# A change to a kernel

A Trainium2 kernel in raw Bass. Each change is traced through the code before it is run; then its result is given, and at the end why.

## The inputs

From the reference program:

~~~python
kernel_name = 'mk_hybrid_d1_jaxref_r8_11f4c0'
~~~

The reference program's inputs, by name, type and shape:

~~~text
L0_attn_a_x: float32 [1, 2048, 128]
L0_attn_a_qkv_w: float32 [384, 128]
L0_attn_a_qkv_b: float32 [384]
L0_attn_a_kn_g: float32 [8]
L0_attn_a_kn_b: float32 [8]
L0_attn_a_vn_g: float32 [8]
L0_attn_a_vn_b: float32 [8]
L0_attn_a_temperature: float32 [16, 1, 1]
L0_attn_a_attn_bias: float32 [16, 8, 8]
L0_attn_a_p1_w: float32 [128, 128]
L0_attn_a_p1_b: float32 [128]
L0_attn_a_p2_w: float32 [128, 128]
L0_attn_a_p2_b: float32 [128]
L0_attn_b_W_w: float32 [3072, 128]
L0_attn_b_W_b: float32 [3072]
L0_attn_b_out_w: float32 [128, 1024]
L0_attn_b_out_b: float32 [128]
L0_ffn_w_gate: int32 [384, 128]
L0_ffn_w_up: int32 [384, 128]
L0_ffn_w_down: int32 [128, 384]
~~~

## The kernel

This version passes the check below. Parts that the changes do not touch are left out, as marked.

~~~python
import math
from contextlib import ExitStack
import concourse.bass as bass
from concourse import mybir
F32 = mybir.dt.float32
F32R = mybir.dt.float32r
F16 = mybir.dt.float16
I32 = mybir.dt.int32
ALU = mybir.AluOpType
ACT = mybir.ActivationFunctionType
AX = mybir.AxisListType.X
P = 128
EPS = 1e-5
BLK = 512
DH = 64
HD = 8
VW = 2 * DH + 1
LAG = 3
RING = 4
# ... lines 20 to 51 left out
def block_program(nc, a):
    T = a["xT"].shape[1]
    C = P
    NT, NB = T // P, T // BLK
    H2 = a["wkq"].shape[0]
    NP = H2 // 2
    FH = a["wd"].shape[0] // P
    assert T == 2048 and a["xT"].shape[0] == C and H2 * DH == 1024 and FH == 3
    with ExitStack() as ctx:
        def sb(name, shape, dt=F32):
            return ctx.enter_context(nc.sbuf_tensor(name, shape, dt))
        def sem(name):
            return ctx.enter_context(nc.semaphore(name))
        ps = ctx.enter_context(nc.psum_tensor("ps", [P, 8, BLK], F32))
        s_ps = ps[:, 0:4, :].rearrange("p (r k) n -> p r k n", r=2)
        o_ps = ps[:, 4:6, :]
# ... lines 68 to 75 stand in the diff
        q1 = [sb(f"q1_{i}", [P, T], F32R) for i in range(2)]
        q2 = [sb(f"q2_{i}", [P, T], F32R) for i in range(2)]
        v_flat = sb("v_all", [P, H2 * NT * VW], F16)
        v_all = v_flat[:].rearrange("p (h t v) -> p h t v", h=H2, t=NT)
        v_head = [sb(f"v_head{i}", [P, NT, VW], F16) for i in range(2)]
        wkq = [sb(f"wkq{i}", [P, P]) for i in range(2)]
        bkq = [sb(f"bkq{i}", [P, 1]) for i in range(2)]
        wo = sb("wo_pair", [P, C])
        unscale = sb("unscale", [P, 1])
        p32 = sb("p32", [P, RING, 2 * BLK])
        p_hi = sb("p_hi", [P, RING, 2 * BLK], F16)
        p_lo = sb("p_lo", [P, RING, 2 * BLK], F16)
        maxes = sb("maxes", [P, NT, NB])
        row_max = sb("row_max", [P, NT])
        neg_max = sb("neg_max", [P, NT])
        shift = sb("shift", [NT, P], F32R)
        rden = sb("rden", [P, 2, 2])
        o_low = sb("o_low", [P, 2, 2, DH])
# ... lines 94 to 101 stand in the diff
        v_scale = sb("v_scale", [P, NP])
        wgu = sb("wgu", [P, 2 * FH, P])
        wd = sb("wd", [P, FH, P])
        room = v_flat[:].bitcast(F32)
        at = [0]
        def carve(n):
            at[0] += n
            assert at[0] <= room.shape[1]
            return room[:, at[0] - n:at[0]]
# ... lines 111 to 125 stand in the diff
        wv = p_hi[:].rearrange("p r n -> p (r n)").bitcast(F32)[:, 0:1024].rearrange("p (j c) -> p j c", c=C)
        wv_sq = p_hi[:].rearrange("p r n -> p (r n)").bitcast(F32)[:, 1024:2048].rearrange("p (j c) -> p j c", c=C)
        ints = p_lo[:].rearrange("p r n -> p (r n)").bitcast(I32)[:, 0:3 * FH * P].rearrange("p (j c) -> p j c", c=P)
# ... lines 129 to 155 stand in the diff
        kq_split = sem("kq_split")
        spread_hi = sem("spread_hi")
        spread_lo = [sem(f"spread_lo{i}") for i in range(2)]
        shift_ready, shift_in = sem("shift_ready"), sem("shift_in")
        neg_max_ready = sem("neg_max_ready")
        aux_done, aux_used = sem("aux_done"), sem("aux_used")
        scores_done, exp_done, hi_done = sem("scores_done"), sem("exp_done"), sem("hi_done")
        lo_pool, lo_dve = sem("lo_pool"), sem("lo_dve")
        pv_done, o_read, o_used = sem("pv_done"), sem("o_read"), sem("o_used")
        stored = sem("stored")
# ... lines 166 to 169 left out
        AUX_FIRST = NB + 4 * NT + 1
# ... lines 171 to 176 left out
            return sum(low_on_dve(q % PAIR, last) == dve for q in range(p + 1))
        LOW_PAIR = {dve: low_count(PAIR - 1, False, dve) for dve in (True, False)}
        block = ctx.enter_context(nc.Block())
        @block.sync
# ... lines 181 to 203 stand in the diff
                sp.dma_start(bkq[i][:], a["bkq"][bass.ds(n, 1), :].rearrange("o (m u) -> (o m) u", u=1)
                             ).then_inc(w_in[i], 16)
            def load_v(i, n):
                sp.dma_start(v_head[i][:].rearrange("p t v -> p (t v)"),
                             v_all[:, bass.ds(n, 1), :, :].rearrange("p o t v -> p (o t v)")).then_inc(v_in[i], 16)
            def load_wo(g):
                sp.dma_start(wo[:], a["woT"][bass.ds(g * P, P), :]).then_inc(wo_in, 16)
                sp.dma_start(unscale[:], v_unscale[:, bass.ds(g, 1)]).then_inc(wo_in, 16)
            def spread(i, n, half):
                cols = slice(half * T // 2, (half + 1) * T // 2)
                sp.wait_ge(kq_split, n * 2 + half + 1)
                sp.dma_start(f32(q1[i][0:DH, cols]), f32(k1[i][DH:P, cols])).then_inc(spread_hi, 16)
                sp.dma_start(f32(q1[i][DH:P, cols]), f32(k1[i][DH:P, cols])).then_inc(spread_hi, 16)
                sp.dma_start(f32(k2[i][DH:P, cols]), f32(k1[i][0:DH, cols])).then_inc(spread_hi, 16)
                sp.wait_ge(spread_hi, n * 96 + half * 48 + 48)
                sp.dma_start(f32(k1[i][DH:P, cols]), f32(q2[i][0:DH, cols])).then_inc(spread_lo[half], 16)
            def place_shift(i, n):
                sp.wait_ge(shift_ready, n + 1)
                for half in range(2):
                    sp.wait_ge(spread_lo[half], n * 16 + 16)
                sp.dma_start(f32(q2[i][0:1, :]).rearrange("o (t n) -> o t n", t=NT), f32(shift[:])).then_inc(shift_in, 16)
            load_w(0, 0)
            load_w(1, 1)
# ... lines 227 to 234 stand in the diff
            place_shift(0, 0)
            for half in range(2):
                spread(1, 1, half)
            def pair_moves(g, last):
# ... lines 239 to 243 left out
                for half in range(2):
                    spread(0, g * 2 + 2, half)
                load_w(1, g * 2 + 3)
                sp.wait_ge(pv_done, g * PAIR + HEAD)
                load_v(0, g * 2 + 2)
                place_shift(0, g * 2 + 2)
                for half in range(2):
                    spread(1, g * 2 + 3, half)
                sp.wait_ge(pv_done, g * PAIR + PAIR)
                load_v(1, g * 2 + 3)
                sp.wait_ge(aux_used, g * AUX_PAIR + aux_before(ROT + PAIR, False))
                load_wo(g + 1)
            with sp.Fori(0, NP - 1) as g:
                pair_moves(g, False)
            pair_moves(NP - 1, True)
            for b in range(NB):
                sp.wait_ge(x_new, 2 * NB + b + 1)
                sp.dma_start(a["out"][:, b * BLK:(b + 1) * BLK], xT[:, b * BLK:(b + 1) * BLK]).then_inc(stored, 16)
            sp.wait_ge(stored, 16 * NB)
        @block.tensor
        def _(pe):
            def cols(b):
                return slice(b * BLK, (b + 1) * BLK)
# ... lines 267 to 279 stand in the diff
                    pe.wait_ge(h_done, n * f + FH * (b + 1))
                    for j in range(FH):
                        last = pe.matmul(ps[:, b, :], wd[:, j, :], ff_h[:, (b % 2) * FH + j, :],
                                         start=(j == 0), stop=(j == FH - 1))
                    last.then_inc(down_done, 1)
                for i in range(n):
                    b, j = divmod(i, FH)
                    pe.wait_ge(normed, NB * k + (2 if i == 0 else NB))
                    if i >= 2:
                        pe.wait_ge(h_done, n * f + i - 1)
                    bank = 4 + 2 * (i % 2)
                    pe.matmul(ps[:, bank, :], wgu[:, j, :], xnT[:, cols(b)], start=True, stop=True)
                    pe.matmul(ps[:, bank + 1, :], wgu[:, FH + j, :], xnT[:, cols(b)], start=True, stop=True
                              ).then_inc(gu_done, 1)
# ... lines 294 to 307 stand in the diff
                pe.matmul(ps[:, b, :], wq, xnT[:, cols(b)], start=True, stop=True).then_inc(q_done, 1)
            pe.wait_ge(kv_moved, 4)
# ... lines 310 to 316 stand in the diff
            for t in range(NT):
                pe.wait_ge(kv_ready, t // 4 + 1)
                last = pe.matmul(ps[:, 4, 0:P], kv[:, t, 0:P], kv[:, t, P:2 * P], start=(t == 0), stop=(t == NT - 1))
            last.then_inc(kvprod_done, 1)
            pe.wait_ge(kv_bd_ready, 1)
            pe.wait_ge(wv_ready, 1)
            for s in range(NB + 2):
                if s < NB:
                    pe.wait_ge(q_moved, s + 1)
                    pe.matmul(ps[:, s, :], kv_bd, qT[:, cols(s)], start=True, stop=True).then_inc(att_done, 1)
                if 1 <= s <= NB:
                    pe.wait_ge(att_moved, s)
                    pe.matmul(ps[:, 3 + s, :], p1w, attT[:, cols(s - 1)], start=True, stop=True).then_inc(p1_done, 1)
                if s >= 2:
                    pe.wait_ge(gelu_done, s - 1)
                    pe.matmul(ps[:, s - 2, :], p2w, hT[:, cols(s - 2)], start=True, stop=True).then_inc(p2_done, 1)
            layernorm(1, lambda b: (x_new, b + 1))
            pe.wait_ge(ff_ready, 1)
            swiglu(0, 1)
            layernorm(2, lambda b: (x_new, NB + b + 1))
            def aux(job, bank):
                out = aux_ps[:, bank, :]
                kind, i = job[0], job[1]
                if kind == "proj":
                    return pe.matmul(out, wkq[i][:], xnT[:, cols(job[2])], start=True, stop=True)
                if kind == "max":
                    t, kb = max_operands(job[2])
                    return pe.matmul(out, q1[i][:, t * P:(t + 1) * P], k1[i][:, cols(kb)], start=True, stop=True)
                if kind == "shift":
                    return pe.transpose(out[0:NT, 0:P], neg_max[:], ident)
                if kind == "turn":
                    for t in range(4):
                        last = pe.transpose(out[:, t * P:(t + 1) * P], o_sb[:, 4 * i + t, :], ident)
                    return last
                return pe.matmul(out, wo[:], oT[:], start=True, stop=True)
            def scores(p, kt):
                i, (qb, kp) = p // HEAD % 2, divmod(p % HEAD, 8)
                k = slice((2 * kp + kt) * P, (2 * kp + kt + 1) * P)
                out = s_ps[:, p % 2, kt, :]
                pe.matmul(out, k1[i][:, k], q1[i][:, cols(qb)], start=True, stop=False)
                last = pe.matmul(out, k2[i][:, k], q2[i][:, cols(qb)], start=False, stop=True)
                if kt == 1:
                    last.then_inc(scores_done, 1)
            def times_v(p):
                i, v = p // HEAD % 2, p % HEAD
                for kt in range(2):
                    k = 2 * (v % 8) + kt
                    for t in range(4):
                        at0 = (t % 2) * VW
                        w = slice(kt * BLK + t * P, kt * BLK + (t + 1) * P)
                        pe.matmul(o_ps[:, t // 2, at0:at0 + VW], p_hi[:, p % RING, w], v_head[i][:, k, :],
                                  start=(k == 0 and t % 2 == 0), stop=False, skip_group_check=True)
                        last = pe.matmul(o_ps[:, t // 2, at0:at0 + DH + 1], p_lo[:, p % RING, w],
                                         v_head[i][:, k, 0:DH + 1], start=False, stop=(k == NT - 1),
                                         skip_group_check=True)
                last.then_inc(pv_done, 1)
            pe.wait_ge(normed, 3 * NB)
# ... lines 374 to 378 left out
            def first_max(n):
                if n == 0:
                    pe.wait_ge(spread_lo[0], 16)
                if n == 16:
# ... lines 383 to 400 stand in the diff
            def tick(g, p, last, first=False):
                c = g * PAIR + p
                n = g * 2 + p // HEAD
                jobs = first_jobs(p) if first else aux_jobs(p, last)
                done = aux_before(p, last, first)
                def side(k):
# ... lines 407 to 411 left out
                    for half in range(2):
                        if job[0] == "max" and job[2] == 16 * half:
                            pe.wait_ge(spread_lo[half], (n + 1) * 16 + 16)
# ... lines 415 to 420 left out
                    pe.wait_ge(aux_used, m if job[0] == "out" else m - 1)
                    aux(job, (done + k) % 2).then_inc(aux_done, 1)
                side(0)
                if not (last and p >= PAIR):
# ... lines 425 to 431 stand in the diff
                    side(1)
                    scores(p, 1)
                else:
                    side(1)
# ... lines 436 to 449 left out
            with pe.Fori(0, NP - 1) as g:
                for p in range(ROT, ROT + PAIR):
                    tick(g, p, False)
            for p in range(ROT, ROT + PAIR):
                tick(NP - 1, p, True)
            layernorm(3, lambda b: (aux_used, (NP - 1) * AUX_PAIR + aux_before(ROT + PAIR, True)))
# ... lines 456 to 484 stand in the diff
                    act.wait_ge(gu_done, n * f + i + 1)
                    if i >= 2:
                        act.wait_ge(h_done, n * f + i - 1)
                    nc.scalar.activation(ff_s[:, i % 2, :], ps[:, 4 + 2 * (i % 2), :], ACT.Silu).then_inc(silu_done, 1)
            act.wait_ge(v_summed, 1)
            nc.scalar.activation(v_norm[:], v_norm[:], ACT.Sqrt, scale=float(C)).then_inc(v_rooted, 1)
            layernorm(0)
            for u in range(4):
# ... lines 493 to 495 left out
                nc.scalar.activation(kv_sq[:, u % 2, :], kv[:, 4 * u:4 * u + 4, :].rearrange("p t n -> p (t n)"),
                                     ACT.Square).then_inc(kv_squared, 1)
                act.wait_ge(q_done, u + 1)
                nc.scalar.activation(qT[:, cols(u)], ps[:, u, :], ACT.Identity, bias=bq).then_inc(q_moved, 1)
                act.wait_ge(kv_summed, u + 1)
                nc.scalar.activation(kv_rstd[:, u, :], kv_rstd[:, u, :], ACT.Sqrt, bias=eps[:], scale=1.0 / HD
                                     ).then_inc(kv_rooted, 1)
            for b in range(NB):
                act.wait_ge(p1_done, b + 1)
                nc.scalar.activation(hT[:, cols(b)], ps[:, 4 + b, :], ACT.Gelu, bias=p1b).then_inc(gelu_done, 1)
# ... lines 506 to 517 stand in the diff
                act.wait_ge(scores_done, c + 1)
                if not (first and p < RING):
                    q = p - RING
                    owner = low_on_dve(q % PAIR, last)
                    act.wait_ge(lo_dve if owner else lo_pool, g * LOW_PAIR[owner] + low_count(q, last, owner))
                nc.scalar.activation(p32[:, p % RING, :], src, ACT.Exp, scale=DH ** -0.5).then_inc(exp_done, 1)
# ... lines 524 to 530 stand in the diff
                for p in range(ROT, ROT + PAIR):
                    tick(g, p, False)
            for p in range(ROT, PAIR):
                tick(NP - 1, p, True)
# ... lines 535 to 537 left out
        def _(dve):
            steps = {"n": 0, "g": None, "per": 0}
            def step_wait(k):
                steps["n"] += k
                dve.wait_ge(dve_step, steps["n"] if steps["g"] is None else steps["g"] * steps["per"] + steps["n"])
            def link(ins):
                ins.then_inc(dve_step, 1)
                step_wait(1)
            def cols(b):
# ... lines 547 to 555 stand in the diff
                def down(b):
                    dve.wait_ge(down_done, NB * f + b + 1)
                    nc.vector.tensor_tensor(xT[:, cols(b)], ps[:, b, :], xT[:, cols(b)], ALU.add
                                            ).then_inc(x_new, 1)
                for i in range(n):
                    b, j = divmod(i, FH)
# ... lines 562 to 564 left out
                    nc.vector.tensor_tensor(ff_h[:, (b % 2) * FH + j, :], ps[:, 5 + 2 * (i % 2), :], ff_s[:, i % 2, :],
                                            ALU.mult).then_inc(h_done, 1)
                    if j == 2 and b:
# ... lines 568 to 580 stand in the diff
            dve.wait_ge(v_rooted, 1)
            link(nc.vector.tensor_scalar(v_norm[:], v_norm[:], 1e-30, None, ALU.max))
            link(nc.vector.tensor_scalar(v_pow[:].bitcast(I32), v_norm[:].bitcast(I32), 0x7F800000, None,
                                         ALU.bitwise_and))
            nc.vector.tensor_scalar(v_unscale[:], v_pow[:], 1.0 / V_LIMIT, None, ALU.mult)
            link(nc.vector.reciprocal(v_scale[:], v_pow[:]))
# ... lines 587 to 602 stand in the diff
            link(nc.vector.tensor_scalar(temp, temp, 1.0 / T, None, ALU.mult))
            layernorm(0)
            def kv_move(u):
# ... lines 606 to 612 stand in the diff
            def kv_sum(u):
                dve.wait_ge(kv_squared, u + 1)
                nc.vector.tensor_reduce(kv_rstd[:, u, :], kv_sq[:, u % 2, :].rearrange("p (g d) -> p g d", d=HD),
                                        AX, ALU.add).then_inc(kv_summed, 1)
            def kv_norm(u):
                dve.wait_ge(kv_rooted, u + 1)
                link(nc.vector.reciprocal(kv_rstd[:, u, :], kv_rstd[:, u, :]))
# ... lines 620 to 629 stand in the diff
            kv_norm(0)
            kv_move(2)
            kv_move(3)
# ... lines 633 to 643 stand in the diff
            def att_move(b):
                dve.wait_ge(att_done, b + 1)
                nc.vector.tensor_tensor(attT[:, cols(b)], ps[:, b, :], xnT[:, cols(b)], ALU.add).then_inc(att_moved, 1)
            def a_out(b):
                link(nc.vector.tensor_tensor(xT[:, cols(b)], xT[:, cols(b)], xnT[:, cols(b)], ALU.add))
                dve.wait_ge(p2_done, b + 1)
                nc.vector.scalar_tensor_tensor(xT[:, cols(b)], ps[:, b, :], p2b, xT[:, cols(b)], ALU.add, ALU.add
# ... lines 651 to 658 left out
            link(nc.vector.tensor_scalar(xT[:], xT[:], y_bias[:], None, ALU.add))
            def take(job, bank, m, n):
                dve.wait_ge(aux_done, m + 1)
                src = aux_ps[:, bank, :]
                kind, i = job[0], job[1]
                if kind == "proj":
                    b = job[2]
                    link(nc.vector.tensor_scalar(k1[i][:, cols(b)], src, bkq[i][:], None, ALU.add))
                    if b % 2:
                        nc.vector.scalar_tensor_tensor(q2[i][:, cols(b)], src, bkq[i][:], f32(k1[i][:, cols(b)]),
                                                       ALU.add, ALU.subtract).then_inc(aux_used, 1)
                        dve.wait_ge(aux_used, m + 1)
                        dve.sem_inc(kq_split)
                    else:
                        nc.vector.scalar_tensor_tensor(q2[i][:, cols(b)], src, bkq[i][:], f32(k1[i][:, cols(b)]),
                                                       ALU.add, ALU.subtract).then_inc(aux_used, 1)
                elif kind == "max":
                    t, kb = max_operands(job[2])
                    ins = nc.vector.tensor_reduce(maxes[:, t, kb:kb + 1], src, AX, ALU.max).then_inc(aux_used, 1)
                    if job[2] == 4 * NT - 1:
                        dve.wait_ge(aux_used, m + 1)
                        link(nc.vector.tensor_reduce(row_max[:], maxes[:], AX, ALU.max))
                        nc.vector.tensor_scalar(neg_max[:], row_max[:], -1.0, P_SCALE * DH ** 0.5, ALU.mult, ALU.add
                                                ).then_inc(neg_max_ready, 1)
                elif kind == "shift":
                    if not (isinstance(n, int) and n < 0):
                        dve.wait_ge(shift_in, n * 16 + 16)
                    nc.vector.tensor_copy(shift[:], src[0:NT, 0:P]).then_inc(aux_used, 1)
                    dve.wait_ge(aux_used, m + 1)
                    dve.sem_inc(shift_ready)
                elif kind == "turn":
                    nc.vector.tensor_scalar(oT[:], src, unscale[:], None, ALU.mult).then_inc(aux_used, 1)
# ... lines 691 to 712 stand in the diff
                c = g * PAIR + p
                dve.wait_ge(hi_done, c + 1)
                if not (isinstance(c, int) and c < RING):
                    dve.wait_ge(pv_done, c - RING + 1)
                nc.vector.tensor_tensor(p_lo[:, p % RING, :], p32[:, p % RING, :], p_hi[:, p % RING, :], ALU.subtract
                                        ).then_inc(lo_dve, 1)
            def o_move(g, q):
                o4 = o_ps[:, :, 0:2 * VW].rearrange("p b (t v) -> p b t v", v=VW)
                qb, i = q // 8 % 4, q // HEAD % 2
                dst = o_sb[:, 4 * qb:4 * qb + 4, i * DH:(i + 1) * DH].rearrange("p (b t) d -> p b t d", b=2)
                dve.wait_ge(pv_done, g * PAIR + q + 1)
                nc.vector.tensor_copy(o_low[:], o4[:, :, :, DH + 1:VW]).then_inc(dve_step, 1)
                nc.vector.reciprocal(rden[:].unsqueeze(3), o4[:, :, :, DH:DH + 1]).then_inc(dve_step, 1)
                step_wait(1)
                nc.vector.tensor_tensor(o_low[:], o4[:, :, :, 0:DH], o_low[:], ALU.add).then_inc(o_read, 1)
                dve.wait_ge(o_read, g * 8 + q // 8 + 1)
                step_wait(1)
                nc.vector.tensor_tensor(dst, o_low[:], rden[:].unsqueeze(3).broadcast_to([P, 2, 2, DH]), ALU.mult
                                        ).then_inc(o_used, 1)
            def tick(g, p, last, first=False):
                jobs = first_jobs(p) if first else aux_jobs(p, last)
                done = aux_before(p, last, first)
                for k, job in enumerate(jobs):
                    m = done + k if first else g * AUX_PAIR + done + k
                    take(job, (done + k) % 2, m, g * 2 + p // HEAD)
# ... lines 738 to 745 left out
            with dve.Fori(0, NP - 1) as g:
# ... lines 747 to 750 left out
            steps["g"], steps["n"] = None, before + (NP - 1) * steps["per"]
            for p in range(ROT, ROT + PAIR):
                tick(NP - 1, p, True)
            layernorm(3)
# ... lines 755 to 766 stand in the diff
                c = g * PAIR + p
                pool.wait_ge(hi_done, c + 1)
                if not (first and p < RING):
                    pool.wait_ge(pv_done, c - RING + 1)
                nc.gpsimd.tensor_tensor(p_lo[:, p % RING, :], p32[:, p % RING, :], p_hi[:, p % RING, :], ALU.subtract
# ... lines 772 to 774 left out
            with pool.Fori(0, NP - 1) as g:
                for p in range(ROT, ROT + PAIR):
                    tick(g, p, False)
            for p in range(ROT, PAIR):
                tick(NP - 1, p, True)
def kernel(**inputs):
    import numpy as np
    import concourse.bacc as bacc
    from concourse.bass_utils import run_bass_kernel_spmd as run
    x = {k.replace("L0_", ""): np.asarray(v) for k, v in inputs.items()}
    C, T, H2, H = 128, x["attn_a_x"].shape[1], 16, 16
# ... lines 786 to 804 stand in the diff
    maps, args = {}, {}
    for name, v in arrays.items():
        v = np.ascontiguousarray(v)
        maps[f"in_{name}"] = v
        args[name] = nc.dram_tensor(f"in_{name}", v.shape, mybir.dt.from_np(v.dtype), kind="ExternalInput").ap()
    args["out"] = nc.dram_tensor("out_xT", (C, T), F32, kind="ExternalOutput").ap()
    block_program(nc, args)
    r = run(nc, [maps], core_ids=[0])
    return np.ascontiguousarray(np.asarray(r.results[0]["out_xT"]).T).reshape(1, T, C)
~~~

## The check

Each version is built for the chip and then run in the instruction-level simulator with its race detector on. The run must end, and the outputs must be finite and agree with the reference within bounds. A version can fail by a data race, a semaphore race, a deadlock, NaN or inf, wrong values, a read of memory that it has not written, or a refusal by the build. The simulator fills memory that was never written with NaN and refuses most reads of bytes that still belong to an earlier tile. The race detector takes semaphore waits and drains, with what follows from them, as order. Queue order serves between TensorE's matmuls and transposes, except in the row-tile case below; on another engine it does not order a compute instruction's write after an earlier compute instruction's read, whatever the distance. It also counts as data races, when nothing orders them, two engines on one PSUM bank and 32-partition quadrant, reads included; two matmuls from different row tiles of one tiling mode into one bank and quadrant; and two Pool instructions in which different Q7 cores both read or both write the same 16 partitions, the cores being counted from each operand's start partition. A wait on an engine's compute instruction covers its earlier compute instructions. Most reads of SBUF or PSUM bytes last written under another tensor's name are refused, padding included.

## Change 1, to the kernel above

~~~diff
--- before.py
+++ after.py
@@ -68,8 +68,11 @@
         aux_ps = ps[:, 6:8, :]
         xT = sb("xT_sb", [P, T])
         xnT = sb("xnT", [P, T])
-        consts = sb("consts", [P, 3, P])
-        ident, centre, mean = (consts[:, i, :] for i in range(3))
+        consts = sb("consts", [P, 4, P])
+        ident, centre, mean, first_row = (consts[:, i, :] for i in range(4))
+        columns = sb("columns", [P, 5 + HD + 8])
+        bq, p1b, p2b, out_b, temp = (columns[:, i:i + 1] for i in range(5))
+        kv_bias8, v_bias = columns[:, 5:5 + HD], columns[:, 5 + HD:]
         eps = sb("eps", [P, 1])
         k1 = [sb(f"k1_{i}", [P, T], F32R) for i in range(2)]
         k2 = [sb(f"k2_{i}", [P, T], F32R) for i in range(2)]
@@ -94,8 +97,6 @@
         o_sb = sb("o_sb", [P, NT, 2 * DH])
         oT = sb("oT", [P, BLK])
         v_unscale = sb("v_unscale", [P, NP])
-        v_bias = sb("v_bias", [P, NP])
-        out_b = sb("out_b", [P, 1])
         y_bias = sb("y_bias", [P, 1])
         v_norm = sb("v_norm", [P, NP])
         v_pow = sb("v_pow", [P, NP])
@@ -111,15 +112,16 @@
         kv = carve(NT * 256).rearrange("p (t n) -> p t n", n=256)
         kv_sq = carve(2048).rearrange("p (r n) -> p r n", r=2)
         qT, attT, hT = carve(T), carve(T), carve(T)
-        wkv = carve(512).rearrange("p (s n) -> p s n", s=2)
+        w_a = carve(5 * P)
+        rows = carve(4 * HD + 256)
+        gb8 = rows[:, 0:4 * HD].rearrange("p (s n) -> p s n", n=HD)
+        wkv, wkv_b = w_a[:, 0:256], rows[:, 4 * HD:]
+        wq, p1w, p2w = (w_a[:, 256 + i * P:256 + (i + 1) * P] for i in range(3))
         wkv_mean = carve(64)
-        wq, p1w, p2w, mask = (carve(P) for _ in range(4))
+        mask = carve(P)
         gamma, beta = carve(256), carve(256)
-        gb8 = carve(4 * HD).rearrange("p (s n) -> p s n", n=HD)
         kv_rstd = carve(4 * 128).rearrange("p (u n) -> p u n", u=4)
-        kv_bias8 = carve(HD)
         kv_bd, kv_bias = carve(P), carve(P)
-        bq, p1b, p2b, temp = (carve(1) for _ in range(4))
         ff_room = room[:, 0:6 * BLK + 2 * BLK]
         ff_h = ff_room[:, 0:6 * BLK].rearrange("p (r n) -> p r n", r=6)
         ff_s = ff_room[:, 6 * BLK:8 * BLK].rearrange("p (r n) -> p r n", r=2)
@@ -129,27 +131,29 @@
         wvT = o_sb[:].rearrange("p t n -> p (t n)")[:, 0:1024]
         woT = o_sb[:].rearrange("p t n -> p (t n)")[:, 1024:2048].rearrange("p (j c) -> p j c", c=C)
         ln_sq = p32[:, :, 0:BLK]
-        ln_std = p32[:, :, BLK:2 * BLK]
+        ln_std = p32[:, 0, BLK:2 * BLK]
+        v32 = p32[:].rearrange("p r n -> p (r n)").rearrange("p (s n) -> p s n", n=BLK)
         def f32(ap):
             return ap.bitcast(F32)
         x_in = [sem(f"x_in{b}") for b in range(NB)]
         const_in, a_in, ff_in, vw_in, bias_in = (
             sem(n) for n in ("const_in", "a_in", "ff_in", "vw_in", "bias_in"))
         dve_step = sem("dve_step")
-        centred, squared, averaged, rooted, normed = (
-            sem(n) for n in ("centred", "squared", "averaged", "rooted", "normed"))
+        centred, squared, averaged, rooted, inverted, spread_std, normed = (
+            sem(n) for n in ("centred", "squared", "averaged", "rooted", "inverted", "spread_std", "normed"))
         kv_done, kv_moved, kv_squared, kv_summed, kv_rooted, kv_scaled, kv_gamma, kv_ready = (
             sem(n) for n in ("kv_done", "kv_moved", "kv_squared", "kv_summed", "kv_rooted", "kv_scaled",
                              "kv_gamma", "kv_ready"))
+        zeros_done = sem("zeros_done")
         gamma_ready, q_done, q_moved, kvprod_done, kv_bd_ready = (
             sem(n) for n in ("gamma_ready", "q_done", "q_moved", "kvprod_done", "kv_bd_ready"))
         att_done, att_moved, p1_done, gelu_done, p2_done, x_new = (
             sem(n) for n in ("att_done", "att_moved", "p1_done", "gelu_done", "p2_done", "x_new"))
         ff_ready, gu_done, silu_done, h_done, down_done = (
             sem(n) for n in ("ff_ready", "gu_done", "silu_done", "h_done", "down_done"))
-        v_summed, v_rooted, wv_scaled, wv_turned, wv_ready, v_done, v_hi_done, v_lo_done, ones_done = (
+        v_summed, v_rooted, wv_scaled, wv_turned, wv_ready, v_done, v_moved, v_lo_done, ones_done = (
             sem(n) for n in ("v_summed", "v_rooted", "wv_scaled", "wv_turned", "wv_ready", "v_done",
-                             "v_hi_done", "v_lo_done", "ones_done"))
+                             "v_moved", "v_lo_done", "ones_done"))
         w_in = [sem(f"w_in{i}") for i in range(2)]
         v_in = [sem(f"v_in{i}") for i in range(2)]
         wo_in = sem("wo_in")
@@ -181,23 +185,10 @@
         def _(sp):
             for b in range(NB):
                 sp.dma_start(xT[:, b * BLK:(b + 1) * BLK], a["xT"][:, b * BLK:(b + 1) * BLK]).then_inc(x_in[b], 16)
-            sp.dma_start(wkv[:, 0, :], a["wqkvT"][:, C:3 * C]).then_inc(a_in, 16)
-            sp.dma_start(wkv[:, 1, :], a["qkvb"][C:3 * C].rearrange("(o n) -> o n", o=1).broadcast_to([P, 2 * C])
+            sp.dma_start(w_a, a["w_a"]).then_inc(a_in, 16)
+            sp.dma_start(rows, a["rows"].rearrange("(o n) -> o n", o=1).broadcast_to([P, 4 * HD + 256])
                          ).then_inc(a_in, 16)
-            sp.dma_start(wq, a["wqkvT"][:, 0:C]).then_inc(a_in, 16)
-            sp.dma_start(bq, a["qkvb"][0:C].rearrange("(n o) -> n o", o=1)).then_inc(a_in, 16)
-            for i, name in enumerate(("kn_g", "vn_g", "kn_b", "vn_b")):
-                sp.dma_start(gb8[:, i, :], a[name].rearrange("(o n) -> o n", o=1).broadcast_to([P, HD])
-                             ).then_inc(a_in, 16)
             sp.dma_start(mask, a["mask"]).then_inc(a_in, 16)
-            sp.dma_start(kv_bias8, a["attn_bias"].rearrange("h d e -> (h d) e")).then_inc(a_in, 16)
-            for h in range(C // HD):
-                sp.dma_start(temp[h * HD:(h + 1) * HD, :], a["temperature"][h:h + 1, 0, :].broadcast_to([HD, 1])
-                             ).then_inc(a_in, 16)
-            sp.dma_start(p1w, a["p1T"]).then_inc(a_in, 16)
-            sp.dma_start(p2w, a["p2T"]).then_inc(a_in, 16)
-            sp.dma_start(p1b, a["p1b"].rearrange("(n o) -> n o", o=1)).then_inc(a_in, 16)
-            sp.dma_start(p2b, a["p2b"].rearrange("(n o) -> n o", o=1)).then_inc(a_in, 16)
             def load_w(i, n):
                 sp.dma_start(wkq[i][:], a["wkq"][bass.ds(n, 1), :, :].rearrange("o c m -> (o c) m")
                              ).then_inc(w_in[i], 16)
@@ -227,8 +218,7 @@
             for half in range(2):
                 spread(0, 0, half)
             sp.wait_ge(v_lo_done, 2 * NT)
-            sp.wait_ge(v_hi_done, 2 * NT)
-            sp.wait_ge(ones_done, 1)
+            sp.wait_ge(ones_done, 3)
             load_v(0, 0)
             load_v(1, 1)
             load_wo(0)
@@ -267,13 +257,18 @@
             def layernorm(k, x_ready):
                 def average(b):
                     pe.wait_ge(squared, NB * k + b + 1)
-                    pe.matmul(ps[:, 4 + b, :], mean, ln_sq[:, b, :], start=True, stop=True).then_inc(averaged, 1)
+                    pe.matmul(ps[32 * b:32 * b + 32, 7, :], mean[:, 0:32], ln_sq[:, b, :], start=True, stop=True
+                              ).then_inc(averaged, 1)
                 for b in range(NB):
                     pe.wait_ge(*x_ready(b))
                     pe.matmul(ps[:, b, :], centre, xT[:, cols(b)], start=True, stop=True).then_inc(centred, 1)
                     if b:
                         average(b - 1)
                 average(NB - 1)
+                pe.wait_ge(inverted, k + 1)
+                for b in range(NB):
+                    pe.matmul(ps[:, 4 + b, :], first_row[32 * b:32 * b + 32, :], ln_std[32 * b:32 * b + 32, :],
+                              start=True, stop=True).then_inc(spread_std, 1)
             def swiglu(f, k):
                 n = NB * FH
                 def down(b):
@@ -294,14 +289,14 @@
                     if j == 1 and b:
                         down(b - 1)
                 down(NB - 1)
-            pe.wait_ge(const_in, 48)
+            pe.wait_ge(const_in, 16)
             layernorm(0, lambda b: (x_in[b], 16))
             pe.wait_ge(gamma_ready, 1)
             for u in range(4):
                 pe.wait_ge(normed, 2 if u == 0 else NB)
                 for t in range(4 * u, 4 * u + 4):
                     last = pe.matmul(ps[:, t // 2, (t % 2) * 256:(t % 2) * 256 + 256], xnT[:, t * P:(t + 1) * P],
-                                     wkv[:, 0, :], start=True, stop=True, skip_group_check=True)
+                                     wkv, start=True, stop=True, skip_group_check=True)
                 last.then_inc(kv_done, 1)
             for b in range(NB):
                 pe.wait_ge(kv_moved, b // 2 + 1)
@@ -310,7 +305,7 @@
             pe.wait_ge(wv_scaled, 1)
             for j in range(NP):
                 pe.transpose(ps[:, 5 + j // 4, (j % 4) * P:(j % 4 + 1) * P], wv[:, j, :], ident)
-            pe.wait_ge(bias_in, 48)
+            pe.wait_ge(bias_in, 32)
             for j in range(NP):
                 last = pe.matmul(ps[:, 7, 0:1], woT[:, j, :], v_bias[:, j:j + 1], start=(j == 0), stop=(j == NP - 1))
             last.then_inc(wv_turned, 1)
@@ -383,18 +378,16 @@
                     pe.wait_ge(spread_lo[1], 16)
                 pe.wait_ge(aux_used, NB + n - 1)
                 aux(("max", 0, n), n % 2).then_inc(aux_done, 1)
-            AHEAD = 8
+            AHEAD = 10
             for i in range(2 * NT):
                 t, half = divmod(i, 2)
                 if i >= 4:
-                    pe.wait_ge(v_lo_done, i - 3)
+                    pe.wait_ge(v_moved, i - 3)
                 pe.matmul(ps[:, i % 4, :], xnT[:, t * P:(t + 1) * P], wvT[:, half * BLK:(half + 1) * BLK],
                           start=True, stop=True).then_inc(v_done, 1)
-                if i >= AHEAD:
-                    first_max(2 * (i - AHEAD))
-                    first_max(2 * (i - AHEAD) + 1)
-            for n in range(2 * (2 * NT - AHEAD), 4 * NT):
-                first_max(n)
+                for n in range(3 * (i - AHEAD), min(3 * (i - AHEAD) + 3, 4 * NT)):
+                    if n >= 0:
+                        first_max(n)
             pe.wait_ge(neg_max_ready, 1)
             pe.wait_ge(aux_used, NB + 4 * NT - 1)
             aux(("shift", 0), (NB + 4 * NT) % 2).then_inc(aux_done, 1)
@@ -425,7 +418,7 @@
                     if p % HEAD == 0:
                         pe.wait_ge(shift_in, n * 16 + 16)
                     if first and p < 2:
-                        pe.wait_ge(v_lo_done, 2 * NT)
+                        pe.wait_ge(v_moved, 2 * NT)
                     else:
                         pe.wait_ge(hi_done, c - 1)
                     scores(p, 0)
@@ -456,29 +449,22 @@
             swiglu(1, 3)
         @block.scalar
         def _(act):
-            for i, name in enumerate(("ident", "centre", "mean")):
-                act.dma_start(consts[:, i, :], a[name]).then_inc(const_in, 16)
+            act.dma_start(consts[:], a["consts"]).then_inc(const_in, 16)
             act.dma_start(wv, a["wv"].rearrange("(j p) c -> p j c", p=P)).then_inc(vw_in, 16)
-            act.dma_start(ints[:, 0:FH, :], a["wg"].rearrange("c (j m) -> c j m", j=FH)).then_inc(ff_in, 16)
-            act.dma_start(ints[:, FH:2 * FH, :], a["wu"].rearrange("c (j m) -> c j m", j=FH)).then_inc(ff_in, 16)
+            act.dma_start(columns[:], a["columns"]).then_inc(bias_in, 16)
+            act.dma_start(ints[:, 0:2 * FH, :], a["wgu"]).then_inc(ff_in, 16)
             act.dma_start(ints[:, 2 * FH:3 * FH, :], a["wd"].rearrange("(j p) d -> p j d", p=P)).then_inc(ff_in, 16)
             act.dma_start(woT, a["woT"].rearrange("(j p) d -> p j d", p=P)).then_inc(bias_in, 16)
-            act.dma_start(v_bias[:], a["bv"]).then_inc(bias_in, 16)
-            act.dma_start(out_b[:], a["outb"].rearrange("(n o) -> n o", o=1)).then_inc(bias_in, 16)
             def cols(b):
                 return slice(b * BLK, (b + 1) * BLK)
             def layernorm(k):
-                def root(b):
-                    act.wait_ge(averaged, NB * k + b + 1)
-                    nc.scalar.activation(ln_std[:, b, :], ps[:, 4 + b, :], ACT.Sqrt, bias=eps[:]).then_inc(rooted, 1)
-                if k == 0:
-                    act.wait_ge(ff_ready, 1)
                 for b in range(NB):
                     act.wait_ge(centred, NB * k + b + 1)
                     nc.scalar.activation(ln_sq[:, b, :], ps[:, b, :], ACT.Square).then_inc(squared, 1)
-                    if b:
-                        root(b - 1)
-                root(NB - 1)
+                act.wait_ge(averaged, NB * k + NB)
+                if k == 0:
+                    act.wait_ge(ff_ready, 1)
+                nc.scalar.activation(ln_std, ps[:, 7, :], ACT.Sqrt, bias=eps[:]).then_inc(rooted, 1)
             def swiglu(f):
                 n = NB * FH
                 for i in range(n):
@@ -506,12 +492,15 @@
             layernorm(1)
             swiglu(0)
             layernorm(2)
+            act.wait_ge(normed, 3 * NB)
             for i in range(2 * NT):
                 t, half = divmod(i, 2)
                 act.wait_ge(v_done, i + 1)
                 nc.scalar.activation(v_all[:, half * 8:half * 8 + 8, t, 0:DH],
-                                     ps[:, i % 4, :].rearrange("p (h d) -> p h d", d=DH), ACT.Copy
-                                     ).then_inc(v_hi_done, 1)
+                                     ps[:, i % 4, :].rearrange("p (h d) -> p h d", d=DH), ACT.Copy)
+                if i >= 8:
+                    act.wait_ge(v_lo_done, i - 7)
+                nc.scalar.activation(v32[:, i % 8, :], ps[:, i % 4, :], ACT.Copy).then_inc(v_moved, 1)
             def tick(g, p, last, first=False):
                 c = g * PAIR + p
                 src = s_ps[:, p % 2, :, :].rearrange("p k n -> p (k n)")
@@ -524,7 +513,7 @@
                 if not (first and p < RING):
                     act.wait_ge(pv_done, c - RING + 1)
                 nc.scalar.activation(p_hi[:, p % RING, :], src, ACT.Exp, scale=DH ** -0.5).then_inc(hi_done, 1)
-            act.wait_ge(normed, 3 * NB)
+            act.wait_ge(v_lo_done, 2 * NT)
             for p in range(ROT):
                 tick(0, p, False, first=True)
             with act.Fori(0, NP - 1) as g:
@@ -547,9 +536,14 @@
                 return slice(b * BLK, (b + 1) * BLK)
             def layernorm(k):
                 for b in range(NB):
-                    dve.wait_ge(rooted, NB * k + b + 1)
-                    link(nc.vector.reciprocal(ln_std[:, b, :], ln_std[:, b, :]))
-                    nc.vector.tensor_tensor(xnT[:, cols(b)], ps[:, b, :], ln_std[:, b, :], ALU.mult
+                    dve.wait_ge(squared, NB * k + b + 1)
+                    nc.vector.tensor_copy(xnT[:, cols(b)], ps[:, b, :]).then_inc(dve_step, 1)
+                dve.wait_ge(rooted, k + 1)
+                nc.vector.reciprocal(ln_std, ln_std).then_inc(inverted, 1)
+                step_wait(NB)
+                for b in range(NB):
+                    dve.wait_ge(spread_std, NB * k + b + 1)
+                    nc.vector.tensor_tensor(xnT[:, cols(b)], ps[:, 4 + b, :], xnT[:, cols(b)], ALU.mult
                                             ).then_inc(normed, 1)
             def swiglu(f):
                 n = NB * FH
@@ -568,13 +562,10 @@
                         down(b - 1)
                 down(NB - 1)
             nc.vector.memset(eps[:], EPS)
-            for i in range(2):
-                link(nc.vector.memset(k2[i][0:DH, :].bitcast(F32), 0.0))
-                nc.vector.memset(k2[i][0:1, :].bitcast(F32), 1.0)
             dve.wait_ge(vw_in, 16)
             link(nc.vector.tensor_tensor(wv_sq, wv, wv, ALU.mult))
             nc.vector.tensor_reduce(v_norm[:], wv_sq, AX, ALU.add).then_inc(v_summed, 1)
-            dve.wait_ge(ff_in, 48)
+            dve.wait_ge(ff_in, 32)
             nc.vector.tensor_scalar(wgu[:], ints[:, 0:2 * FH, :], 1.0 / 127.0, None, ALU.mult)
             nc.vector.tensor_scalar(wd[:], ints[:, 2 * FH:3 * FH, :], 1.0 / 127.0, None, ALU.mult
                                     ).then_inc(ff_ready, 1)
@@ -587,16 +578,18 @@
             link(nc.vector.tensor_scalar(v_scale[:], v_scale[:], V_LIMIT, None, ALU.mult))
             nc.vector.tensor_tensor(wv, wv, v_scale[:].unsqueeze(2).broadcast_to([P, NP, C]), ALU.mult
                                     ).then_inc(wv_scaled, 1)
-            dve.wait_ge(a_in, 16 * (14 + C // HD))
-            w8 = wkv.rearrange("p s (h d) -> p (s h) d", d=HD)
-            link(nc.vector.tensor_reduce(wkv_mean, w8, AX, ALU.add))
-            link(nc.vector.scalar_tensor_tensor(w8, wkv_mean.unsqueeze(2).broadcast_to([P, 64, HD]), -1.0 / HD, w8,
-                                                ALU.mult, ALU.add))
+            dve.wait_ge(a_in, 48)
+            for w in (wkv, wkv_b):
+                w8 = w.rearrange("p (h d) -> p h d", d=HD)
+                link(nc.vector.tensor_reduce(wkv_mean[:, 0:32], w8, AX, ALU.add))
+                link(nc.vector.scalar_tensor_tensor(w8, wkv_mean[:, 0:32].unsqueeze(2).broadcast_to([P, 32, HD]),
+                                                    -1.0 / HD, w8, ALU.mult, ALU.add))
             for s in range(2):
                 for dst, i in ((gamma, s), (beta, 2 + s)):
                     last = nc.vector.tensor_copy(dst[:, s * C:(s + 1) * C].rearrange("p (h d) -> p h d", d=HD),
                                                  gb8[:, i, :].unsqueeze(1).broadcast_to([P, C // HD, HD]))
             last.then_inc(gamma_ready, 1)
+            dve.wait_ge(bias_in, 32)
             nc.vector.tensor_tensor(kv_bias.rearrange("p (h e) -> p h e", e=HD),
                                     mask.rearrange("p (h e) -> p h e", e=HD),
                                     kv_bias8.unsqueeze(1).broadcast_to([P, C // HD, HD]), ALU.mult)
@@ -606,7 +599,7 @@
                 dve.wait_ge(kv_done, u + 1)
                 nc.vector.tensor_tensor(kv[:, 4 * u:4 * u + 4, :],
                                         ps[:, 2 * u:2 * u + 2, :].rearrange("p b (t n) -> p (b t) n", n=256),
-                                        wkv[:, 1, :].unsqueeze(1).broadcast_to([P, 4, 256]), ALU.add
+                                        wkv_b.unsqueeze(1).broadcast_to([P, 4, 256]), ALU.add
                                         ).then_inc(kv_moved, 1)
             def groups(u):
                 return kv[:, 4 * u:4 * u + 4, :].rearrange("p t (h d) -> p (t h) d", d=HD)
@@ -620,10 +613,6 @@
                 nc.vector.tensor_tensor(groups(u), groups(u),
                                         kv_rstd[:, u, :].unsqueeze(2).broadcast_to([P, 128, HD]), ALU.mult
                                         ).then_inc(kv_scaled, 1)
-            def kv_beta(u):
-                dve.wait_ge(kv_gamma, u + 1)
-                nc.vector.tensor_tensor(kv[:, 4 * u:4 * u + 4, :], kv[:, 4 * u:4 * u + 4, :],
-                                        beta.unsqueeze(1).broadcast_to([P, 4, 256]), ALU.add).then_inc(kv_ready, 1)
             kv_move(0)
             kv_move(1)
             kv_sum(0)
@@ -633,11 +622,9 @@
             for u in range(1, 4):
                 kv_sum(u)
                 kv_norm(u)
-                kv_beta(u - 1)
             dve.wait_ge(wv_turned, 1)
             nc.vector.tensor_copy(wvT.rearrange("p (b n) -> p b n", b=2), ps[:, 5:7, :])
             nc.vector.tensor_scalar(y_bias[:], ps[:, 7, 0:1], out_b[:], None, ALU.add).then_inc(wv_ready, 1)
-            kv_beta(3)
             dve.wait_ge(kvprod_done, 1)
             link(nc.vector.scalar_tensor_tensor(kv_bd, ps[:, 4, 0:P], temp, mask, ALU.mult, ALU.mult))
             nc.vector.tensor_tensor(kv_bd, kv_bd, kv_bias, ALU.add).then_inc(kv_bd_ready, 1)
@@ -691,22 +678,10 @@
                 else:
                     nc.vector.tensor_tensor(xT[:, cols(job[1])], src, xT[:, cols(job[1])], ALU.add
                                             ).then_inc(aux_used, 1)
-            def v_low(i):
-                t, half = divmod(i, 2)
-                dve.wait_ge(v_hi_done, i + 1)
-                nc.vector.tensor_tensor(v_all[:, half * 8:half * 8 + 8, t, DH + 1:VW],
-                                        ps[:, i % 4, :].rearrange("p (h d) -> p h d", d=DH),
-                                        v_all[:, half * 8:half * 8 + 8, t, 0:DH], ALU.subtract).then_inc(v_lo_done, 1)
             dve.wait_ge(w_in[0], 32)
             for b in range(NB):
                 take(("proj", 0, b), b % 2, b, -1)
-            AHEAD = 8
-            for i in range(2 * NT):
-                v_low(i)
-                if i >= AHEAD:
-                    for n in (2 * (i - AHEAD), 2 * (i - AHEAD) + 1):
-                        take(("max", 0, n), n % 2, NB + n, -1)
-            for n in range(2 * (2 * NT - AHEAD), 4 * NT):
+            for n in range(4 * NT):
                 take(("max", 0, n), n % 2, NB + n, -1)
             take(("shift", 0), (NB + 4 * NT) % 2, NB + 4 * NT, -1)
             def low(g, p, last):
@@ -755,12 +730,28 @@
             swiglu(1)
         @block.gpsimd
         def _(pool):
+            for i in range(2):
+                nc.gpsimd.memset(k2[i][0:DH, :].bitcast(F32), 0.0).then_inc(zeros_done, 1)
+            for i in range(2):
+                pool.wait_ge(zeros_done, i + 1)
+                nc.gpsimd.memset(k2[i][0:1, :].bitcast(F32), 1.0).then_inc(ones_done, 1)
             for u in range(4):
+                kv_u = kv[:, 4 * u:4 * u + 4, :]
                 pool.wait_ge(kv_scaled, u + 1)
-                nc.gpsimd.tensor_tensor(kv[:, 4 * u:4 * u + 4, :], kv[:, 4 * u:4 * u + 4, :],
-                                        gamma.unsqueeze(1).broadcast_to([P, 4, 256]), ALU.mult).then_inc(kv_gamma, 1)
+                nc.gpsimd.tensor_tensor(kv_u, kv_u, gamma.unsqueeze(1).broadcast_to([P, 4, 256]), ALU.mult
+                                        ).then_inc(kv_gamma, 1)
+                pool.wait_ge(kv_gamma, u + 1)
+                nc.gpsimd.tensor_tensor(kv_u, kv_u, beta.unsqueeze(1).broadcast_to([P, 4, 256]), ALU.add
+                                        ).then_inc(kv_ready, 1)
             pool.wait_ge(x_new, 2 * NB)
             nc.gpsimd.memset(v_all[:, :, :, DH:DH + 1], 1.0).then_inc(ones_done, 1)
+            for i in range(2 * NT):
+                t, half = divmod(i, 2)
+                heads = slice(half * 8, half * 8 + 8)
+                pool.wait_ge(v_moved, i + 1)
+                nc.gpsimd.tensor_tensor(v_all[:, heads, t, DH + 1:VW],
+                                        v32[:, i % 8, :].rearrange("p (h d) -> p h d", d=DH),
+                                        v_all[:, heads, t, 0:DH], ALU.subtract).then_inc(v_lo_done, 1)
             def tick(g, p, last, first=False):
                 if low_on_dve(p % PAIR, last):
                     return
@@ -786,19 +777,24 @@
     W, bW = x["attn_b_W_w"], x["attn_b_W_b"]
     D = H2 * DH
     by_head = lambda w: w.reshape(H2, DH, *w.shape[1:])
+    eye = np.eye(C, dtype=np.float32)
+    first_row = np.zeros((C, C), np.float32)
+    first_row[::32] = 1.0
     arrays = {
         "xT": x["attn_a_x"][0].T,
-        "wqkvT": x["attn_a_qkv_w"].T, "qkvb": x["attn_a_qkv_b"],
-        "kn_g": x["attn_a_kn_g"], "vn_g": x["attn_a_vn_g"], "kn_b": x["attn_a_kn_b"], "vn_b": x["attn_a_vn_b"],
-        "temperature": x["attn_a_temperature"], "attn_bias": x["attn_a_attn_bias"],
-        "p1T": x["attn_a_p1_w"].T, "p1b": x["attn_a_p1_b"], "p2T": x["attn_a_p2_w"].T, "p2b": x["attn_a_p2_b"],
+        "w_a": np.concatenate([x["attn_a_qkv_w"][C:], x["attn_a_qkv_w"][:C], x["attn_a_p1_w"], x["attn_a_p2_w"]]).T,
+        "rows": np.concatenate([x["attn_a_kn_g"], x["attn_a_vn_g"], x["attn_a_kn_b"], x["attn_a_vn_b"],
+                                x["attn_a_qkv_b"][C:]]),
+        "columns": np.concatenate([
+            np.stack([x["attn_a_qkv_b"][:C], x["attn_a_p1_b"], x["attn_a_p2_b"], x["attn_b_out_b"],
+                      np.repeat(x["attn_a_temperature"].reshape(-1), C // H)], axis=1),
+            x["attn_a_attn_bias"].reshape(C, C // H), bW[2 * D:].reshape(D // C, C).T], axis=1),
         "wkq": np.concatenate([by_head(W[D:2 * D]), by_head(W[0:D])], axis=1).transpose(0, 2, 1),
         "bkq": np.concatenate([by_head(bW[D:2 * D]), by_head(bW[0:D])], axis=1),
-        "wv": W[2 * D:], "bv": bW[2 * D:].reshape(D // C, C).T, "woT": x["attn_b_out_w"].T, "outb": x["attn_b_out_b"],
-        "wg": x["ffn_w_gate"].T, "wu": x["ffn_w_up"].T, "wd": x["ffn_w_down"].T,
-        "ident": np.eye(C, dtype=np.float32),
-        "centre": np.eye(C, dtype=np.float32) - np.float32(1.0 / C),
-        "mean": np.full((C, C), 1.0 / C, np.float32),
+        "wv": W[2 * D:], "woT": x["attn_b_out_w"].T,
+        "wgu": np.concatenate([x["ffn_w_gate"], x["ffn_w_up"]]).reshape(-1, C, C).transpose(2, 0, 1),
+        "wd": x["ffn_w_down"].T,
+        "consts": np.stack([eye, eye - np.float32(1.0 / C), np.full((C, C), 1.0 / C, np.float32), first_row], axis=1),
         "mask": np.kron(np.eye(H, dtype=np.float32), np.ones((C // H, C // H), np.float32)),
     }
     nc = bacc.Bacc("TRN2", target_bir_lowering=False, num_devices=1)
~~~

### Trace

1. Hunks in order.
   - Allocation: `consts` gets a fourth slice, and `columns` replaces small tensors and carves.
   - Carves: `w_a` and `rows` replace separate areas.
   - Views and semaphores: `ln_std` shrinks to one slot and `v32` views `p32`. New semaphores are `inverted`, `spread_std`, `zeros_done` and `v_moved`.
   - SP: packed loads, `ones_done` to 3.
   - PE: averages go to bank 7 by quadrant, then `first_row` matmuls to banks 4 to 7. The `const_in` and `bias_in` counts change, and the v loop waits on `v_moved` with `AHEAD = 10`.
   - ACT: packed loads, one Sqrt, a v32 copy.
   - DVE: xnT copy then multiply; `kv_beta`, `v_low` and the k2 memsets go.
   - Pool: memsets, beta, v low.
   - Host: packed arrays.

2. Space. The large parts in bytes per partition are xT/xnT 16384, consts 2048, k1/k2/q1/q2 65536, v_all 66048, v_head 8256, p32/p_hi/p_lo 32768, o_sb and oT 10240, and wgu/wd 4608. The smaller ones are wkq 1024, wo 512, shift 512, o_low 1024, maxes and its two relatives 384, columns 84, and about 170 of tiny tensors. The sum is about 209600 against about 208 KiB; even 32-byte rounding of the tiny ones fits. The carve total is 6144 + 6144 + 640 + 288 + 64 + 128 + 512 + 512 + 256 = 14688 of 16512 words.

3. Packed shapes. `w_a` is 256+128+128+128 = 640 columns, with wq at 256. `rows` is 32+256 = 288, with gb8 order g,g,b,b. `columns` is 5+8+8 = 21, in the order bq, p1b, p2b, out_b, temp. `wgu` reshapes to [6,128,128] and transposes to [c,j,m], which is what `ints[:, 0:2 * FH, :]` expects. Each agrees.

4. DMA counts. a_in has three DMAs and is waited at 48. ff_in has two, waited at 32. bias_in has columns and woT, waited at 32. const_in has one, waited at 16. Does ACT read `bq` before columns land? ACT waits `q_done`, PE waited `kv_moved`, and DVE's kv_move follows `dve.wait_ge(bias_in, 32)`. p1b comes later still; temp, p2b and out_b are read by DVE after that wait. PE waits bias_in itself for v_bias. Closed by the chain.

5. Averages. Block b writes `ps[32 * b:32 * b + 32, 7, :]` with K=128, M=32: column tiles 0, 32, 64, 96 of one row tile. The Trainium skill's TensorE page allows such starts, with the column tile taken from the output partition. ACT reads bank 7 after `averaged` 4k+4, when all four quadrants are written. Was bank 7 free before? At k=1, PE waited gelu_done 4. At k=2, down(3) waited for h_done 12. At k=3, the aux_used target covers all aux reads.

6. Spread. All 32 rows of quadrant b of ln_std hold the same reciprocal. `first_row[::32] = 1.0` selects row 32b, so the output broadcasts it to 128 partitions. Four row tiles write four different banks 4+b, so the row-tile rule on a shared bank is not met. Bank 7 at b=3 was read by the Sqrt; PE waits `inverted`. Could spread_std=1 come from a later row tile? The skill's TensorE page states that concurrent matmuls complete in program order, so the count means what it says.

7. Banks 0 to 3 in layernorm. DVE copies bank b after `squared` 4k+b+1, so ACT has left that bank and PE is on another. The next PE writer there waits `normed` or h_done, which are later DVE completions. For kv with u=0, normed 2 suffices: banks 0 and 1, block 0. u=2 onto banks 4 and 5 waits normed 4. swiglu i=0 writes banks 4 and 5 after normed 4k+2, when both are read; i=1 waits for all.

8. xnT is now overwritten earlier, at `squared`. Are old readers finished? For k=1, a_out's read is linked and att_move's read is covered through att_moved, PE and p2_done. PE's reads precede the centre matmul in its queue, whose completion leads to squared. For k=2 and k=3 the gate and proj matmuls precede the centring likewise. The in-place multiply follows `step_wait(NB)`: four increments, four counted, and no link intervenes.

9. eps and ln_std. The memset of eps precedes ff_ready on DVE, and ACT waits ff_ready before the first Sqrt that reads eps. The next layernorm's Sqrt rewrites ln_std only after the next averages, queued behind the spread matmuls that read it.

10. k2 on Pool. Zeros for both, then row 0 after zeros_done 1 and 2; a same-engine write after write is therefore waited for. Does PE scores see them without its own wait? SP waits `ones_done` 3 before place_shift(0, 0), and PE waits shift_in before scores. k2[1] is covered by the same wait. The spread DMAs write k2 partitions 64 up, which are disjoint.

11. kv beta. Pool waits its own kv_gamma u+1, then increments kv_ready; PE waits kv_ready t//4+1. beta itself was written before gamma_ready, and kv_scaled covers that. Four increments for four chunks.

12. v loop. i=0: PE bank 0, ACT writes v_all hi, then v32 slot 0, v_moved 1; Pool reads both. Does v_moved cover the hi copy, which has no increment? A wait on an engine's compute instruction covers its earlier compute instructions. i=4: PE reuses bank 0 after v_moved 1, which follows both ACT reads. i=8: ACT waits v_lo_done 1 before slot 0. i=31: v_lo_done 24 before slot 7, last used by 23. The first v32 write follows normed 12, so PE's reads of ln_sq and ln_std are done. Pool touches no PSUM.

13. After it, ACT waits v_lo_done 32 before Exp writes p32 and p_hi. SP waits it before load_v; it implies v_moved 32 and the hi writes. PE's first scores wait v_moved 32, the last readers of banks 0 to 3 being ACT.

14. Max schedule. i=10 gives n=0..2, i=20 gives 30..32, i=31 gives range(63, 64). All 64 once, in order, matching DVE's loop. Deadlock? In the max takes DVE waits only aux_done and its own increments. spread_lo needs kq_split from the proj takes, issued by SP before its v_lo_done wait. Pool needs only ACT and x_new 8. No cycle. Lines 374-378 are left out.

15. Room reuse. ACT and Pool write v_all over kv, ff_h, rows and w_a. ACT's v_done follows swiglu(0) in PE's queue, and Pool waits x_new 8. DVE reads of ff_s precede h_done, which the down matmuls waited for. Nothing remains live there.

16. The riskiest new access is the spread of ln_std across row tiles into banks 4 to 7, closed by `pe.wait_ge(inverted, k + 1)`, distinct banks and the in-order completions behind `spread_std`. No fault was found; the forecast is that the version passes, with residual doubt over unprinted lines.

Verdict before the run: it passes the check (chance of passing: 82 in 100).

### Result

The version passed the check.

## Why change 1 passed

A near version failed with a data race:

~~~text
PsumBankConflict: PSUM bank conflict (core 0): DVE READ(ps) and the earlier Activation READ(ps) both use PSUM bank 0, partitions 0-31, and nothing orders them: the earlier instruction is Activation instruction #8 and engine DVE is only synchronized with Activation instructions through #7.
Prior Instruction I-4722 : ACT Activation wait:S[centred]>=1 out=[dt.float32@p32_set:[[4096, 128], [1, 512]]] in=[dt.float32@ps_set:[[4096, 128], [1, 512]], 0, 1, 0] func=ActivationFunctionType.Square  update:S[squared]++1
Current Instruction I-5934 : DVE TensorCopy wait:S[centred]>=1 out=[dt.float32@xnT_set:[[2048, 128], [1, 512]]] in=[dt.float32@ps_set:[[4096, 128], [1, 512]]]  update:S[dve_step]++1
~~~

From that version to this one:

~~~diff
--- before.py
+++ after.py
@@ -537,5 +537,5 @@
             def layernorm(k):
                 for b in range(NB):
-                    dve.wait_ge(centred, NB * k + b + 1)
+                    dve.wait_ge(squared, NB * k + b + 1)
                     nc.vector.tensor_copy(xnT[:, cols(b)], ps[:, b, :]).then_inc(dve_step, 1)
                 dve.wait_ge(rooted, k + 1)
~~~

The place that could most easily break is the new early read of the centred block. On ACT, `nc.scalar.activation(ln_sq[:, b, :], ps[:, b, :], ACT.Square).then_inc(squared, 1)` reads bank b. On DVE, `nc.vector.tensor_copy(xnT[:, cols(b)], ps[:, b, :])` reads the same bank. `dve.wait_ge(squared, NB * k + b + 1)` puts the copy after the Square, and the Square itself waits for `centred`, so the matmul's result is covered too.

The near version waits on `centred` in that one line. Both engines then start from the same PE increment and nothing orders them. The message names I-4722, the Square, and I-5934, the TensorCopy, both with `S[centred]>=1`, both reading bank 0, partitions 0-31; DVE is synchronized with Activation only through #7, while the Square is #8.

The deciding rule is in the message and in the Trainium skill's PSUM page: two engines may not access one bank and quadrant at once, reads against reads included. The page measured ScalarE-read with VectorE-read raising `PSUM_COLLISION`, mostly with wrong data, so the near version's pair is a real hazard on trn2; this kernel on a chip is not run.

The other new PSUM paths are ordered as well: `inverted` follows the Sqrt's read of bank 7, and each multiply waits for `spread_std`.

The trace in hindsight. The forecast was right. Step 7 decided it: it states that DVE copies bank b after `squared` 4k+b+1, "so ACT has left that bank", which is exactly the order the near version lacks. Step 16 ranked the spread across row tiles as the riskiest access instead; that pick is a judgement, and the near run shows a nearer risk at the copy.

The space sum near 209600 bytes, the carve total of 14688 words, the max schedule ending in range(63, 64) and the slot reuse at i=31 with v_lo_done 24 all recount the same.

The pass settles, for the simulator, the doubt over the unprinted lines admitted in steps 14 and 16, and the uncounted hi copy in step 12.

To carry over. When a change lets a second engine read the result of a matmul in a PSUM bank and quadrant where another engine also reads that result, check that one of the two reads is ordered after the other's completion and not only after the matmul that filled the bank.
